# A change to a kernel

A Trainium2 kernel in Tile. Each change is traced through the code before it is run; then its result is given, and at the end why.

## The inputs

From the reference program:

~~~python
kernel_name = 'mk_prb_d2_jaxref_r8_89f004'
~~~

The reference program's inputs, by name, type and shape:

~~~text
L0_attn_x: float32 [2, 1024, 128]
L0_attn_bv_q: float32 [16, 8]
L0_attn_bv_k: float32 [16, 8]
L0_attn_bv_v: float32 [16, 8]
L0_ffn_gw: float32 [128, 32]
L0_ffn_gb: float32 [32]
L0_ffn_w1: float32 [32, 128, 64]
L0_ffn_b1: float32 [32, 64]
L0_ffn_w3: float32 [32, 128, 64]
L0_ffn_b3: float32 [32, 64]
L0_ffn_w2: float32 [32, 64, 128]
L0_ffn_b2: float32 [32, 128]
L0_ffn_sw1: float32 [128, 128]
L0_ffn_sb1: float32 [128]
L0_ffn_sw3: float32 [128, 128]
L0_ffn_sb3: float32 [128]
L0_ffn_sw2: float32 [128, 128]
L0_ffn_sb2: float32 [128]
L1_attn_pos_emb_k: float32 [256, 8]
L1_attn_Wq: float32 [128, 128]
L1_attn_Wk: float32 [128, 128]
L1_attn_Wv: float32 [128, 128]
L1_attn_Wproj: float32 [128, 128]
L1_ffn_gate_w: float32 [16, 128]
L1_ffn_gate_bias: float32 [16]
L1_ffn_gate_proj: float32 [16, 176, 128]
L1_ffn_up_proj: float32 [16, 176, 128]
L1_ffn_down_proj: float32 [16, 128, 176]
L1_ffn_shared_gate_w: float32 [352, 128]
L1_ffn_shared_up_w: float32 [352, 128]
L1_ffn_shared_down_w: float32 [128, 352]
~~~

## The kernel

This version passes the check below. Parts that the changes do not touch are left out, as marked.

~~~python
import math
from contextlib import ExitStack
from functools import partial
import concourse.bass as bass
import concourse.tile as tile
from concourse import mybir
# ... lines 7 to 12 stand in the diff
PSUM = bass.MemoryType.PSUM
DRAM = bass.MemoryType.DRAM
P = 128
D = 128
B = 2
T = 1024
NT = T // P
TB = 512
NB = T // TB
H = 16
HD = D // H
NS = 4
NG = 4
EPS = 1e-5
BIG = 3.0e38
E0, I0, K0, G0, KG0 = 32, 64, 4, 8, 4
E1, I1, K1, G1, KG1 = 16, 176, 4, 4, 2
M0 = E0 * I0 // P
SH1 = 2 * I1
I1H = I1 // 2
WX = 4 * I1H + 2 * D
NBLK = (B * T * K1 + E1 * (P - 1)) // P
NTT = B * NT
NBLK0 = -(-((T * K0 + E0 * (P - 1)) // P) // 4) * 4
NQ0 = NBLK0 // 4
# ... lines 38 to 41 left out
def fused_layers_kernel(ctx: ExitStack, tc: tile.TileContext, a: dict, out: bass.AP):
    nc = tc.nc
    const = ctx.enter_context(tc.tile_pool(name="const", bufs=1))
    l1w = ctx.enter_context(tc.tile_pool(name="w1pool", bufs=1, side="right"))
    moe_pool = tc.tile_pool(name="moe", bufs=2, side="right")
    moe = moe_pool.__enter__()
    dram = ctx.enter_context(tc.tile_pool(name="dram", bufs=1, space=DRAM))
    psum = {}
    def psum_pools(n_big, n_acc, n_ffn, n_sm):
        held = ExitStack()
        for name, n in (("big", n_big), ("acc", n_acc), ("ffn", n_ffn), ("sm", n_sm)):
            if n:
                psum[name] = held.enter_context(tc.tile_pool(name=f"ps_{name}{n_sm}", bufs=n, space=PSUM))
        return held
    def big():
        return psum["big"].tile([P, 2, TB], F32, tag="big", name="big")
    def acc():
        return psum["acc"].tile([P, TB], F32, tag="acc", name="acc")
    def small():
        if "sm" not in psum:
            return big()[:, 0, :]
        return psum["sm"].tile([P, TB], F32, tag="sm", name="sm")
    def quads(t):
        return t.rearrange("p (i c) -> p i c", c=P)
    banks = psum_pools(3, 1, 1, 0)
    early = ctx.enter_context(tc.tile_pool(name="early", bufs=1))
    l0_pool = tc.tile_pool(name="l0", bufs=1)
    l0 = l0_pool.__enter__()
    def load(pool, name, shape, src=None):
        t = pool.tile(shape, F32, tag=name, name=name, bufs=1)
        nc.sync.dma_start(t, a[name] if src is None else src)
        return t
    def load_row(pool, name, n):
        return load(pool, name, [P, n], a[name].partition_broadcast(P))
    xs = [l0.tile([P, NT, D], F32, tag=f"x{b}", name=f"x{b}") for b in range(B)]
    for b, q in ((0, 0), (0, 1), (1, None)):
        t = slice(0, NT) if q is None else slice(4 * q, 4 * q + 4)
        nc.sync.dma_start(xs[b][:, t, :], a["x"][b].rearrange("(i p) d -> p i d", p=P)[:, t, :])
    bvq = load(const, "bv_q", [P, 1])
    bvk = load(const, "bv_k", [P, 1])
# ... lines 82 to 92 stand in the diff
    sw3 = load(l0, "sw3", [P, D])
    sb3 = load(l0, "sb3", [P, 1])
    sw2 = load(l0, "sw2", [P, D])
    sb2 = load(l0, "sb2", [P, 1])
    gate_w = load(l1w, "gate_w", [P, E1])
    gate_b = load_row(l1w, "gate_b", E1)
    sgw = load(moe, "sgw", [P, SH1])
    suw = load(moe, "suw", [P, SH1])
    sdw = moe.tile([P, 3, D], F32, tag="sdw", name="sdw", bufs=1)
    nc.sync.dma_start(sdw[:, 0:2, :], a["sdw"][0:256, :].rearrange("(m p) d -> p m d", p=P))
    nc.sync.dma_start(sdw[0:SH1 - 256, 2, :], a["sdw"][256:SH1, :])
    wq = load(const, "wq", [P, D])
    wk = load(const, "wk", [P, D])
    wv = load(const, "wv", [P, D])
    wp = load(const, "wp", [P, D])
    pos = const.tile([P, 2 * RAD], F32, tag="pos", name="pos")
    for m in range(H):
        nc.sync.dma_start(pos[m * HD:(m + 1) * HD, :], a["posT"])
    ident = const.tile([P, P], F32, tag="ident", name="ident")
    make_identity(nc, ident)
    mask = const.tile([P, NS], F32, tag="mask", name="mask")
    nc.vector.tensor_reduce(
        mask, ident.rearrange("p (r s d) -> p s r d", r=NG, s=NS), AX.XY, ALU.add
    )
    def sign(src, name):
        pos_ = const.tile([P, 1], F32, tag=name + "p", name=name + "p")
        neg_ = const.tile([P, 1], F32, tag=name + "n", name=name + "n")
        sg = const.tile([P, 1], F32, tag=name + "s", name=name + "s")
        nc.vector.tensor_scalar(pos_, src, 0.0, None, ALU.is_gt)
        nc.vector.tensor_scalar(neg_, src, 0.0, None, ALU.is_lt)
        nc.vector.tensor_sub(sg, pos_, neg_)
        return sg
    sq, sk, sv = sign(bvq, "sq"), sign(bvk, "sk"), sign(bvv, "sv")
    sqk = const.tile([P, 1], F32, tag="sqk", name="sqk")
    nc.vector.tensor_mul(sqk, sq, sk)
    mqk = const.tile([P, NS], F32, tag="mqk", name="mqk")
    nc.vector.tensor_scalar(mqk, mask, sqk, None, ALU.mult)
    msv = const.tile([P, NS], F32, tag="msv", name="msv")
    nc.vector.tensor_scalar(msv, mask, sv, None, ALU.mult)
    posd = const.tile([P, 2 * RAD], F32, tag="posd", name="posd")
# ... lines 133 to 136 left out
    is_aux = const.tile([P, NS], F32, tag="is_aux", name="is_aux")
    not_aux = const.tile([P, NS], F32, tag="not_aux", name="not_aux")
    pick = const.tile([P, D], F32, tag="pick", name="pick")
    for s in range(NS):
        rows = ident.rearrange("p (r c) -> p r c", r=NG)[:, :, aux[s]:aux[s] + 1]
        nc.vector.tensor_reduce(is_aux[:, s:s + 1], rows, AX.XY, ALU.add)
# ... lines 143 to 146 left out
    nc.vector.tensor_scalar(not_aux, is_aux, -1.0, 1.0, ALU.mult, ALU.add)
    k_add = const.tile([P, 2, NS], F32, tag="k_add", name="k_add")
    for i, col in enumerate((lo_col, hi_col)):
        nc.vector.tensor_scalar(k_add[:, i, :], not_aux, col, None, ALU.mult)
# ... lines 151 to 153 left out
    rev = const.tile([P, E0], F32, tag="rev", name="rev")
# ... lines 155 to 163 left out
    nc.gpsimd.affine_select(out=lower, in_=lower, pattern=[[1, E1], [-1, E1]], compare_op=ALU.is_ge,
                            fill=0.0, base=-1, channel_multiplier=0)
    filled = l1w.tile([P, NTT], F32, tag="filled", name="filled")
    nc.gpsimd.iota(filled, [[P, NTT]], base=0, channel_multiplier=0, allow_small_or_imprecise_dtypes=True)
    block_no = l1w.tile([P, NBLK], F32, tag="block_no", name="block_no")
    nc.gpsimd.iota(block_no, [[1, NBLK]], base=0, channel_multiplier=0, allow_small_or_imprecise_dtypes=True)
    zeros = const.tile([P, D], F32, tag="zeros", name="zeros")
    nc.gpsimd.memset(zeros, 0.0)
    twice = l0.tile([M0, 2], F32, tag="twice", name="twice")
    nc.gpsimd.iota(twice, [[1, 2]], base=0, channel_multiplier=2, allow_small_or_imprecise_dtypes=True)
    def layernorm(x, xn, pool, tiles=range(NT)):
        st = pool.tile([P, NT, 6], F32, tag="ln_st", name="ln_st")
        mv = pool.tile([P, NT, 2], F32, tag="ln_mv", name="ln_mv")
        for i in tiles:
# ... lines 178 to 194 stand in the diff
                ALU.subtract, ALU.mult,
            )
    def transpose_tokens(xn, xT, blocks=range(NB)):
        for q in blocks:
            ps = quads(small())
            for i in range(4):
                t = 4 * q + i
                nc.tensor.transpose(ps[:, i, :], xn[:, t * D:(t + 1) * D], ident)
            dst = quads(xT[:, q * TB:(q + 1) * TB])
            if q % 2:
                nc.scalar.copy(dst, ps)
            else:
                nc.vector.tensor_copy(dst, ps)
    def spread(col, n):
        return col.unsqueeze(2).to_broadcast([P, col.shape[1], n])
    def top_k(work, n_rows, n, k, pool, tag, each=None):
# ... lines 211 to 214 left out
        for j in range(k):
# ... lines 216 to 218 left out
            nc.vector.tensor_tensor(eq, eq, order, ALU.mult)
# ... lines 220 to 230 left out
            if j < k - 1:
                nc.vector.scalar_tensor_tensor(work, one, -BIG, work, ALU.mult, ALU.add)
# ... lines 233 to 264 left out
    def gate_logits(xT, w, n):
        ps = small()[:, 0:NT * n].rearrange("p (t n) -> p t n", n=n)
# ... lines 267 to 269 left out
    def keep_rows(eng, dst, y, rows, first):
        if first:
            eng.tensor_scalar(dst, y, rows, None, ALU.mult)
        else:
            eng.scalar_tensor_tensor(dst, y, rows, dst, ALU.mult, ALU.add)
    units, opened, closed, last_exp = [], [], [0], {}
    later = []
    def ffn_block(parts, xT, tok, yT, bias_mm, out_bias):
        held = {}
        for i, part in enumerate(parts):
            units.append((part, xT, tok, held, i == 0, i == len(parts) - 1, yT, bias_mm, out_bias))
    def open_unit(weigh=nc.gpsimd):
        (m, wa, wb, w2m, ba, bb, rows), xT, tok = units[len(opened)][:3]
        if rows is not None:
            cb = moe.tile([P, TB], F32, tag="cb", name="cb", bufs=3)
            for lo, hi, src in rows:
                nc.sync.dma_start(cb[lo:hi, :], src[tok:tok + TB].partition_broadcast(hi - lo))
        hh = big()
        nc.tensor.matmul(hh[0:m, 0, :], wa, xT, start=True, stop=True)
        nc.tensor.matmul(hh[0:m, 1, :], wb, xT, start=True, stop=True)
        sg = moe.tile([P, TB], F32, tag="sg", name="sg")
        t = moe.tile([P, TB], F32, tag="t", name="t")
        h = moe.tile([P, TB], F32, tag="h", name="h", bufs=4)
# ... lines 293 to 301 stand in the diff
            nc.vector.scalar_tensor_tensor(h[0:m], hh[0:m, 1, :], bb, t[0:m], ALU.add, ALU.mult)
        if rows is not None:
            weigh.tensor_mul(h[0:m], h[0:m], cb[0:m])
        opened.append(h)
    def close_unit():
        (m, _, _, w2m, _, _, _), _, _, held, first, last, yT, bias_mm, out_bias = units[closed[0]]
        h = opened[closed[0]]
        opened[closed[0]] = None
        closed[0] += 1
        if first:
            held["y"] = psum["ffn"].tile([P, TB], F32, tag="ffn", name="ffn")
        y = held["y"]
        nc.tensor.matmul(y, w2m, h[0:m], start=first, stop=last and bias_mm is None)
        if last:
            yT = yT()
            if bias_mm is not None:
                nc.tensor.matmul(y, bias_mm[0], bias_mm[1], start=False, stop=True)
            if out_bias is not None:
                nc.vector.tensor_scalar(yT, y, out_bias, None, ALU.add)
            else:
                nc.scalar.copy(yT, y)
# ... lines 323 to 326 left out
    slots0_x = dram.tile([NBLK0 * P, D], F32, tag="slots0_x", name="slots0_x")
    slots0_y = dram.tile([NBLK0 * P, D], F32, tag="slots0_y", name="slots0_y")
    cw0_rows = dram.tile([E0, T], F32, tag="cw0", name="cw0")
    xn0, xT0, cwT0 = {}, {}, {}
    U32 = mybir.dt.uint32
    def regroup0(i):
        by_row = wx0.rearrange("(e p) w -> p e w", p=P)
        if i < 2:
            nc.sync.dma_start(by_row[:, :, P + i * I0:P + (i + 1) * I0],
                              a[("w1", "w3")[i]].rearrange("p (e w) -> p e w", e=E0))
        else:
            lo, c = ((0, slice(0, P)), (I0, slice(2 * P, 3 * P)))[i - 2]
            nc.sync.dma_start(wx0.rearrange("(e p) w -> e p w", p=P)[:, lo:lo + I0, c],
                              a["w2"].rearrange("(e p) d -> e p d", p=I0))
            nc.sync.dma_start(by_row[I0 - lo:P - lo, :, c], zeros[0:I0].unsqueeze(1).to_broadcast([I0, E0, D]))
# ... lines 342 to 347 left out
    def normed0(b, tiles):
        if b not in xn0:
            xn0[b] = l0.tile([P, T], F32, tag=f"xn{b}", name=f"xn{b}")
        layernorm(xs[b], xn0[b], l0, tiles)
    def turned0(b, blocks):
        if b not in xT0:
            xT0[b] = l0.tile([P, T], F32, tag=f"xT{b}", name=f"xT{b}")
        transpose_tokens(xn0[b], xT0[b], blocks)
    cw_of = {}
    def gate0(b):
        ps = gate_logits(xT0[b], gw, E0)
# ... lines 359 to 361 left out
        nc.vector.tensor_tensor(sc, ps, gb.unsqueeze(1).to_broadcast([P, NT, E0]), ALU.add)
# ... lines 363 to 366 left out
        nc.vector.tensor_reduce(red, sc, AX.X, ALU.add)
        nc.vector.reciprocal(red, red)
        nc.vector.tensor_tensor(sc, sc, spread(red, E0), ALU.mult)
# ... lines 370 to 377 left out
        nc.vector.tensor_scalar(less, keep, -1.0, BIG, ALU.add, ALU.mult)
        wide = [P, NT, G0, E0 // G0]
        s4, w4 = (t.rearrange("p t (g m) -> p t g m", g=G0) for t in (sc, work[:, :, 0:E0]))
        nc.vector.tensor_tensor(w4, s4, keep.unsqueeze(3).to_broadcast(wide), ALU.mult)
        nc.vector.tensor_tensor(w4, w4, less.unsqueeze(3).to_broadcast(wide), ALU.add)
        yield
        if b == 0:
# ... lines 385 to 388 left out
            nc.vector.scalar_tensor_tensor(cw, rest[:, :, 0:E0], GONE, sc, ALU.is_equal, ALU.mult)
# ... lines 390 to 400 left out
            nc.vector.tensor_tensor(chosen0[j], number.unsqueeze(1).to_broadcast([P, NT, E0]),
                                    spread(which[:, :, j], E0), ALU.is_equal)
            if j % 2:
                yield
        nc.vector.tensor_add(some0, chosen0[0], chosen0[1])
        nc.vector.tensor_add(some0, some0, chosen0[2])
        yield
        nc.vector.tensor_add(some0, some0, chosen0[3])
        cw = cw_of[b] = l0.tile([P, NT, E0], F32, tag="cw", name="cw")
        nc.vector.tensor_mul(cw, some0, sc)
    chosen0 = [l0.tile([P, NT, E0], F32, tag=f"chosen0{j}", name=f"chosen0{j}") for j in range(K0)]
    some0 = l0.tile([P, NT, E0], F32, tag="some0", name="some0")
    share0 = moe.tile([P, NT, K0], F32, tag="share0", name="share0", bufs=1)
# ... lines 414 to 426 stand in the diff
        for q in range(NB):
            ps = quads(small())
            for i in range(4):
                nc.tensor.transpose(ps[0:E0, i, :], cw_of[b][:, 4 * q + i, :], ident)
            nc.vector.tensor_copy(quads(cwT0[b][:, q * TB:(q + 1) * TB]), ps[0:E0])
        if b == 0:
            nc.sync.dma_start(cw0_rows, cwT0[b])
    def counted0(b):
        ps = small()
        some = some0.rearrange("p t e -> p (t e)")
        for i, m in enumerate((ahead, ones)):
            nc.tensor.matmul(ps[:, i * NT * E0:(i + 1) * NT * E0], m, some, start=True, stop=True)
        counted[b] = [l0.tile([P, NT, E0], F32, tag=n, name="counted") for n in ("sc", "work")]
        for i, t in enumerate(counted[b]):
            nc.vector.tensor_copy(t.rearrange("p t e -> p (t e)"), ps[:, i * NT * E0:(i + 1) * NT * E0])
    def sort0(b):
        yield
        rank, in_tile = counted[b]
        at = l0.tile([P, NT, E0], F32, tag="rest", name="at0")
# ... lines 446 to 456 left out
        nc.vector.tensor_reduce(n_blk, full, AX.X, ALU.add)
# ... lines 458 to 467 left out
        nc.vector.tensor_scalar(first, first, float(P), None, ALU.mult)
        nc.vector.tensor_tensor(at, at, first.unsqueeze(1).to_broadcast([P, NT, E0]), ALU.add)
        yield
        slot = l0.tile([P, NT, K0], F32, tag="slot0f", name="slot0f")
        for j in range(K0):
            nc.vector.tensor_mul(some0, chosen0[j], at)
            nc.vector.tensor_reduce(slot[:, :, j], some0, AX.X, ALU.add)
            yield
        nc.vector.tensor_copy(slot0, slot)
        row = l0.tile([P, NBLK0], F32, tag="row0f", name="row0f")
        for lo in range(0, NBLK0, NT):
            nc.vector.tensor_tensor(rank, end.unsqueeze(1).to_broadcast([P, NT, E0]),
                                    spread(block_no[:, lo:lo + NT], E0), ALU.is_le)
            nc.vector.tensor_reduce(row[:, lo:lo + NT], rank, AX.X, ALU.add)
            if lo // NT % 2:
                yield
        nc.vector.tensor_scalar(row, row, float(E0 - 1), None, ALU.min)
        nc.vector.tensor_scalar(row0, row[0:1, :], float(P), None, ALU.mult)
        hot[b] = l0.tile([M0, 2, NBLK0], F32, tag="hot", name="hot")
        for i in range(2):
            nc.vector.tensor_scalar(hot[b][:, i, :], row[0:M0, :], twice[:, i:i + 1], None, ALU.is_equal)
    def biased0(b):
        ps = small()
        for m in range(2):
# ... lines 492 to 498 stand in the diff
    scatters0 = []
    def scatter0(b, i):
        t, j = i // K0, i % K0
        d = nc.gpsimd.indirect_dma_start(
            slots0_x[:, :], bass.IndirectOffsetOnAxis(ap=slot0[:, t, j:j + 1], axis=0),
            xn0[b][:, t * D:(t + 1) * D], None
        )
        tc.declare_no_dep(d.ins, group="scatters0", reason="every choice has a slot of its own")
        tc.add_to_no_dep_group("scatters0", d.ins)
        scatters0.append(d.ins.name)
# ... lines 509 to 520 stand in the diff
                mybir.DependencyClass.Sync, mybir.DependencyReason.DATA), reason="any slot")
        for k, row in enumerate(rows):
# ... lines 523 to 529 stand in the diff
        quad_xT[g] = moe.tile([P, 4, P], F32, tag="sg", name="bxT0")
        nc.vector.tensor_copy(quad_xT[g], ps)
    def hidden0(g):
        ps = psum["ffn"].tile([P, TB], F32, tag="ffn", name="hidden").rearrange("p (m j c) -> p m j c", m=2, j=2)
        w, xT = quad_w[g], quad_xT.pop(g)
        for j in range(2):
            for m in range(2):
                for h in range(2):
                    c = (1 - h) * P + m * I0
                    nc.tensor.matmul(ps[I0 * h:I0 * (h + 1), m, j, :], w[:, 2 * j + h, c:c + I0],
                                     xT[:, 2 * j + h, :], start=True, stop=True)
        t = moe.tile([P, 4, P], F32, tag="h", name="bh0", bufs=4)
        sg, quad_h[g] = t[:, 0:2, :], t[:, 2:4, :]
        for j in range(2):
            ba, bb = (bias0[:, m, 2 * g + j:2 * g + j + 1] for m in range(2))
            e = nc.scalar.activation(sg[:, j, :], ps[:, 0, j, :], AF.Sigmoid, bias=ba)
            last_exp["name"] = e.ins.name
            nc.vector.scalar_tensor_tensor(sg[:, j, :], ps[:, 0, j, :], ba, sg[:, j, :], ALU.add, ALU.mult)
            nc.vector.scalar_tensor_tensor(quad_h[g][:, j, :], ps[:, 1, j, :], bb, sg[:, j, :], ALU.add, ALU.mult)
    def outputs0(g):
        ps = small()
# ... lines 551 to 555 left out
        y = moe.tile([P, 4, P], F32, tag="cb", name="by0", bufs=3)
        nc.scalar.copy(y, quads(ps))
        nc.sync.dma_start(slots0_y[4 * g * P:4 * (g + 1) * P, :].rearrange("(i p) d -> p i d", p=P), y)
    fetched0 = {}
    def gather0(b, i):
        t, j = i // K0, i % K0
        y = moe.tile([P, D], F32, tag="got0", name="got0", bufs=6)
        d = nc.gpsimd.indirect_dma_start(
            y, None, slots0_y[:, :], bass.IndirectOffsetOnAxis(ap=slot0[:, t, j:j + 1], axis=0)
        )
        paced(d)
        fetched0[b, i] = y
    def gathered0(b, i):
        t, j = i // K0, i % K0
        x = xs[b][:, t, :]
# ... lines 571 to 577 stand in the diff
        def output(q):
            yT0[b, q] = moe.tile([P, TB], F32, tag="yT", name="yT")
            return yT0[b, q]
        for q in range(NB):
            ffn_block(parts, xT0[b][:, q * TB:(q + 1) * TB], q * TB, partial(output, q),
                      (b2, cwT0[b][:, q * TB:(q + 1) * TB]), sb2)
    attn0, yT0, masked, y_of, at_of = {}, {}, {}, {}, {}
    steps0 = [(b, s, q, kt) for b in range(B) for s in range(NS) for q in range(NB)
              for kt in range(4 * (q + 1))]
    def scores0(i):
        b, s, q, kt = steps0[i]
        if kt == 0:
            if q == 0:
                masked[b, s] = l0.tile([P, T], F32, tag="qm", name="qm", bufs=2)
            c = slice(q * TB, (q + 1) * TB)
            nc.vector.tensor_scalar(masked[b, s][:, c], xT0[b][:, c], mqk[:, s:s + 1], None, ALU.mult)
            if s == q == 0:
                attn0[b] = l0.tile([P, T], F32, tag="attn", name="attn")
        off = max(0, kt * P - q * TB)
        halves = [big(), big()]
        for r in (2, 3, 0, 1):
            g = slice(32 * r, 32 * r + 32)
            nc.tensor.matmul(
                halves[r // 2][:, r % 2, off:TB], xT0[b][g, kt * P:(kt + 1) * P],
                masked[b, s][g, q * TB + off:(q + 1) * TB], start=True, stop=True,
            )
        at = l0.tile([P, NG, TB], F32, tag="at", name="at", bufs=2)
# ... lines 605 to 613 left out
            )
        at_of[i] = at
    def values0(i):
        b, s, q, kt = steps0[i]
        off = max(0, kt * P - q * TB)
        last = 4 * (q + 1) - 1
        if kt == 0:
            y_of[b, s, q] = acc()
        y, at = y_of[b, s, q], at_of.pop(i)
        for r in range(NG):
            nc.tensor.matmul(
                y[32 * r:32 * r + 32, off:TB], xn0[b][:, kt * P + 32 * r:kt * P + 32 * r + 32],
                at[:, r, off:TB], start=(kt == 0), stop=(kt == last),
            )
# ... lines 628 to 639 stand in the diff
            nc.vector.tensor_add(x2s[b][:, 4 * q:4 * q + 4, :], xs[b][:, 4 * q:4 * q + 4, :], ps)
    def normed1(b, tiles=range(NT)):
# ... lines 642 to 650 stand in the diff
        ps = gate_logits(xT1[b], gate_w, E1)
        sc = l1w.tile([P, NT, E1], F32, tag="sc", name="sc1")
        sf = l1w.tile([P, NT, E1], F32, tag="sf", name="sf1")
        red = l1w.tile([P, NT], F32, tag="red", name="red1")
        nc.scalar.activation(sc, ps, AF.Sigmoid)
        nc.vector.tensor_tensor(sf, sc, gate_b.unsqueeze(1).to_broadcast([P, NT, E1]), ALU.add)
        keep = yield from top_groups(sf, E1, G1, KG1, l1w, "g1")
        wide = [P, NT * G1, E1 // G1]
        kw = keep.rearrange("p t g -> p (t g)").unsqueeze(2).to_broadcast(wide)
        s4 = sf.rearrange("p t (g m) -> p (t g) m", g=G1)
        nc.vector.tensor_tensor(s4, s4, kw, ALU.mult)
        mine = slice(b * NT, (b + 1) * NT)
        yield from top_k(sf, NT, E1, K1, l1w, "e1", [t[:, mine, :] for t in chosen])
        for j in range(K1):
            nc.vector.tensor_mul(sf, chosen[j][:, mine, :], sc)
            nc.vector.tensor_reduce(share[:, mine, j], sf, AX.X, ALU.add)
            yield
        nc.vector.tensor_reduce(red, share[:, mine, :], AX.X, ALU.add)
        nc.vector.tensor_scalar(red, red, 1e-20, None, ALU.add)
        nc.vector.reciprocal(red, red)
        nc.vector.tensor_tensor(share[:, mine, :], share[:, mine, :], spread(red, K1), ALU.mult)
    slot_of = l1w.tile([P, NTT, K1], U32, tag="slot_of", name="slot_of")
    weight_row = l1w.tile([1, NBLK], U32, tag="weight_row", name="weight_row")
    def sort1():
        wide = [P, NTT, E1]
        some = l1w.tile(wide, F32, tag="some", name="some")
        at = l1w.tile(wide, F32, tag="at", name="at1")
        count = l1w.tile([P, 4, E1], F32, tag="count", name="count")
        n_tok, n_blk, start_, end_ = (count[:, i, :] for i in range(4))
        slot = l1w.tile([P, NTT, K1], F32, tag="slot", name="slot")
# ... lines 681 to 685 left out
        ps = small()
# ... lines 687 to 699 left out
        nc.vector.tensor_reduce(n_blk, some, AX.X, ALU.add)
        yield
        nc.vector.tensor_tensor(some, lower, n_blk.unsqueeze(1).to_broadcast(by_e), ALU.mult)
        nc.vector.tensor_reduce(start_, some, AX.X, ALU.add)
        nc.vector.tensor_add(end_, start_, n_blk)
        nc.vector.tensor_scalar(start_, start_, float(P), None, ALU.mult)
        yield
        nc.vector.tensor_tensor(at, at, start_.unsqueeze(1).to_broadcast(wide), ALU.add)
        for j in range(K1):
            nc.vector.tensor_mul(some, chosen[j], at)
            nc.vector.tensor_reduce(slot[:, :, j], some, AX.X, ALU.add)
# ... lines 711 to 713 left out
        for lo in range(0, NBLK, NTT):
# ... lines 715 to 718 left out
            nc.vector.tensor_reduce(row[:, lo:lo + n], some[:, 0:n, :], AX.X, ALU.add)
            yield
        nc.vector.tensor_scalar(row, row, float(E1 - 1), float(P), ALU.min, ALU.mult)
# ... lines 722 to 737 left out
    def scatter(i):
        t, j = i // K1, i % K1
        x = xn1[t // NT][:, (t % NT) * D:(t % NT + 1) * D]
# ... lines 741 to 743 left out
        tc.declare_no_dep(d.ins, group="scatters", reason="every choice has a slot of its own")
        tc.add_to_no_dep_group("scatters", d.ins)
        scatters.append(d.ins.name)
# ... lines 747 to 755 left out
    def gathered(i):
        t, j = i // K1, i % K1
        x = x2s[t // NT][:, t % NT, :]
        y = fetched.pop(i)
        nc.gpsimd.tensor_scalar(y, y, share[:, t, j:j + 1], None, ALU.mult)
# ... lines 761 to 763 left out
    def result(b, q):
        (nc.sync if b else nc.gpsimd).dma_start(out[b, q * TB:(q + 1) * TB, :].rearrange("(i p) d -> p i d", p=P),
                          x2s[b][:, 4 * q:4 * q + 4, :])
    held = {}
    block_w, block_x, block_xT, block_h, block_y, first_row = {}, {}, {}, {}, {}, {}
    def fetch_w(i):
        if i >= NBLK:
            return
        if i % 6 < 4:
            t = const.tile([P, T], F32, tag=("xn10", "xn11", "xT10", "xT11")[i % 6], name="blockw")
        else:
            t = held["p"][i % 2][:, 0:T]
        if i % 4 == 0:
            n = min(4, NBLK - i)
            _, rows = nc.values_load_multi_w_load_instructions(
# ... lines 779 to 784 left out
    def fetch_x(g):
# ... lines 786 to 788 left out
        if g < 2:
            t = quads(pools["late"].tile([P, TB], F32, tag=("x0", "yu")[g], name="bx"))
        else:
            t = quads(held["p"][0][:, T + TB * (g % 2):T + TB * (g % 2 + 1)])
# ... lines 793 to 799 left out
    def turn_x(g):
# ... lines 801 to 803 left out
        ps = quads(small())
# ... lines 805 to 807 left out
        t = quads(held["p"][1][:, T + TB * (g % 2):T + TB * (g % 2 + 1)])
        nc.scalar.copy(t[:, 0:n, :], ps[:, 0:n, :])
        block_xT[g] = t
    def hidden(i):
        w, xT = block_w[i], block_xT[i // 4][:, i % 4, :]
        ps = quads(small())[0:I1H]
        for j in range(4):
            nc.tensor.matmul(ps[:, j, :], w[:, j * I1H:(j + 1) * I1H], xT, start=True, stop=True)
        sg = w[0:I1H, WX:WX + 2 * P].rearrange("p (i c) -> p i c", c=P)
        h = pools["late"].tile([P, 2, P], F32, tag="bh", name="bh", bufs=3)[0:I1H]
        nc.scalar.activation(sg, ps[:, 0:2, :], AF.Sigmoid)
        nc.vector.tensor_mul(sg, ps[:, 0:2, :], sg)
        nc.vector.tensor_mul(h, ps[:, 2:4, :], sg)
        block_h[i] = h
    def outputs(i):
        g, n = i // 4, min(4, NBLK - i // 4 * 4)
        if i % 4 == 0:
            block_y[g] = quads(small())
        ps, h, w = block_y[g], block_h.pop(i), block_w.pop(i)
# ... lines 827 to 829 left out
        if i % 4 == n - 1:
            t = quads(pools["late"].tile([P, TB], F32, tag="yu", name="by"))
            nc.scalar.copy(t[:, 0:n, :], ps[:, 0:n, :])
# ... lines 833 to 835 left out
    def experts():
        held["p"] = [pools["late"].tile([P, NG * TB], F32, tag="p", name="room", bufs=2) for _ in range(2)]
# ... lines 838 to 850 left out
    def folded1(b, q):
        ps = quads(small())
        for i in range(4):
            nc.tensor.transpose(ps[:, i, :], yT1[b, q][:, i * P:(i + 1) * P], ident)
        x = x2s[b][:, 4 * q:4 * q + 4, :]
        nc.vector.tensor_add(x, x, ps)
    def blocks1(b, blocks=range(NB)):
        parts = []
        for m in range(3):
            n = min(P, SH1 - m * P)
            parts.append((n, sgw[:, m * P:m * P + n], suw[:, m * P:m * P + n], sdw[0:n, m, :], None, None, None))
        def output(q):
            yT1[b, q] = moe.tile([P, TB], F32, tag="yT", name="yT")
            later.append([2, folded1, (b, q)])
            return yT1[b, q]
        for q in blocks:
            ffn_block(parts, xT1[b][:, q * TB:(q + 1) * TB], None, partial(output, q), None, None)
    groups = [(b, s, q) for b in range(B) for s in range(NS) for q in range(NB)]
    LEAD = 10
    full, head, near, qa, negmax, yacc, probs = {}, {}, {}, {}, {}, {}, {}
    attn = {}
    pools = {}
    N_BOUNCE = 10
# ... lines 874 to 879 stand in the diff
                nc.gpsimd.memset(t, 0.0)
                negmax[s, i] = t
    def bounce_rows(i):
        t = dram.tile([NG, P, W], F32, tag=f"bounce{i}", name=f"bounce{i}")
        for r in range(NG):
            nc.sync.dma_start(t[r, :, 0:P - 1], zeros[:, 0:P - 1])
        bounces.append(t)
    def four_banks():
        if "sm" in psum:
            return [small() for _ in range(NG)]
        pairs = [big(), big()]
        return [pairs[r // 2][:, r % 2, :] for r in range(NG)]
    def rows_of(r):
        return slice(32 * r, 32 * r + 32)
    def projections(b):
        qf = early.tile([P, T], F32, tag="qf", name="qf")
        kf = early.tile([P, T], F32, tag="kf", name="kf")
        v = early.tile([P, NT, D], F32, tag="vf", name="vf")
        for q in range(NB):
            c = slice(q * TB, (q + 1) * TB)
            ps = small()
            nc.tensor.matmul(ps, wq, xT1[b][:, c], start=True, stop=True)
            nc.scalar.mul(qf[:, c], ps, 1.0 / math.sqrt(HD))
            ps = small()
            nc.tensor.matmul(ps, wk, xT1[b][:, c], start=True, stop=True)
            nc.scalar.copy(kf[:, c], ps)
            ps = quads(small())
            for i in range(4):
                t = q * TB + i * P
                nc.tensor.matmul(ps[:, i, :], xT1[b][:, t:t + P], wv, start=True, stop=True)
            nc.scalar.copy(v[:, 4 * q:4 * q + 4, :], ps)
        full[b] = qf, kf, v
    def queries(b, s):
        qs = early.tile([P, T], F32, tag="qs", name="qs", bufs=2)
        nc.vector.tensor_scalar(qs, full[b][0], mask[:, s:s + 1], None, ALU.mult)
        head[b, s] = (qs,)
    def operands(b, s):
        l1 = pools["l1"]
        _, kf, v = full[b]
        ks = []
        for i, name in enumerate(("kls", "khs")):
            t = l1.tile([P, T], F32, tag=name, name=name, bufs=2)
            nc.gpsimd.tensor_scalar(t, kf, not_aux[:, s:s + 1], k_add[:, i, s:s + 1], ALU.mult, ALU.add)
            ks.append(t)
# ... lines 924 to 929 left out
    def by_position(n, pair):
        b, s, q = groups[n]
        qs = head[b, s][0]
        ps = [t.rearrange("p (j w) -> p j w", j=2) for t in four_banks()]
# ... lines 934 to 940 left out
        for r in range(NG):
            nc.scalar.copy(rel[:, :, r, 0:2 * RAD], ps[r])
# ... lines 943 to 961 left out
    def positions(n, pair):
        by_position(n, pair)
# ... lines 964 to 968 left out
    def scan(n, i, half):
        b, s, q = groups[n]
        l1 = pools["l1"]
        qs, kl, kh, _ = head[b, s]
        qt = 4 * q + i
        ps = four_banks()
# ... lines 975 to 990 left out
        for k0, k1, close in pieces:
            slot = len(used)
            used.append(slot)
            for r in range(NG):
                part = ps[r][:, (k0 - lo) * P:(k1 - lo) * P]
                if close:
                    junk = l1.tile([P, NEAR], F32, tag="junk", name="junk")
                    w0 = (k0 - (qt - 1)) * P
                    nc.vector.tensor_tensor_reduce(
                        junk[:, 0:(k1 - k0) * P], part, near[n, i][:, r, w0:w0 + (k1 - k0) * P],
                        1.0, -BIG, ALU.add, ALU.max, mx[:, r, slot:slot + 1],
# ... lines 1002 to 1007 left out
    def augment(n):
        b, s, q = groups[n]
        ps = small()
# ... lines 1011 to 1017 left out
    def scores(n, kt):
        b, s, q = groups[n]
        _, kl, kh, _ = head[b, s]
        ps = [small() for _ in range(NG)]
# ... lines 1022 to 1055 left out
    def unload(n):
        b, s, q = groups[n]
        late = pools["late"]
        if s == q == 0:
            attn[b] = [late.tile([P, T], F32, tag=name, name=name) for name in ("attn1", "sums")]
        yu = late.tile([P, TB], F32, tag="yu", name="yu")
        nc.scalar.copy(yu, yacc[n])
        for dst, rows in zip(attn[b], (mask, is_aux)):
            keep_rows(nc.vector, dst[:, q * TB:(q + 1) * TB], yu, rows[:, s:s + 1], s == 0)
    def finish(b, q):
        y, sums = attn[b]
        for i in range(4):
            c = slice(q * TB + i * P, q * TB + (i + 1) * P)
            ps = small()
            nc.tensor.matmul(ps[:, 0:P], pick, sums[:, c], start=True, stop=True)
            inv = pools["late"].tile([P, P], F32, tag="inv", name="inv", bufs=2)
            nc.vector.reciprocal(inv, ps[:, 0:P])
            nc.vector.tensor_mul(y[:, c], y[:, c], inv)
    def project(b, q):
        y = attn[b][0]
        ps = quads(small())
        for i in range(4):
            c = slice(q * TB + i * P, q * TB + (i + 1) * P)
            nc.tensor.matmul(ps[:, i, :], y[:, c], wp, start=True, stop=True)
        x = x2s[b][:, 4 * q:4 * q + 4, :]
        nc.vector.tensor_add(x, x, ps)
        if b:
            result(b, q)
    begin = {}
    def at_step(t, f, *args):
        begin.setdefault(t, []).append((f, args))
    for n, (b, s, q) in enumerate(groups):
        t0 = 8 * n - LEAD
        if q == 0:
            if s == 0:
                at_step(t0 - 8, projections, b)
            at_step(t0 - 7, queries, b, s)
# ... lines 1093 to 1099 stand in the diff
        extra.setdefault((c, slot), []).append((f, args))
    def one_part(gen):
        next(gen, None)
    MID, END = 1, 2
    FIRST, LAST = range(NT // 2), range(NT // 2, NT)
    def every(c0, gen, per):
        for n in range(20):
            at(c0 + int(n / per), one_part, gen, slot=MID)
    at(0, normed0, 0, FIRST)
    at(0, turned0, 0, (0,))
    at(1, normed0, 0, LAST)
    at(3, turned0, 0, (1,))
    every(4, gate0(0), 1.75)
# ... lines 1113 to 1121 stand in the diff
        at(16 + 3 * i, regroup0, i)
    at(13, normed0, 1, FIRST)
    at(14, normed0, 1, LAST)
    at(15, turned0, 1, (0,), slot=END)
    at(16, turned0, 1, (1,), slot=END)
# ... lines 1127 to 1140 stand in the diff
        at(c - 1, turn0, g, slot=END)
# ... lines 1142 to 1155 stand in the diff
        at(30 + N_BOUNCE + i, clear, i)
    for i in range(4):
        at(62 + 4 * i, regroup, i)
# ... lines 1159 to 1194 stand in the diff
    def events(c, slot):
        for f, args in extra.get((c, slot), ()):
            f(*args)
    with tc.manual_schedule(engines={mybir.EngineType.PE}):
        for c in range(max(extra)[0] + 1):
            events(c, 0)
            if c < N_ATT:
                scores0(c)
            events(c, MID)
            if 0 < c <= N_ATT:
                values0(c - 1)
            events(c, END)
            for entry in list(later):
                entry[0] -= 1
# ... lines 1209 to 1211 left out
        for _, f, args in later:
# ... lines 1213 to 1227 left out
    def beside(t, f, *args):
        aside.setdefault(t, []).append((f, args))
    def routing():
        yield from gate1(1)
        yield from sort1()
    route = routing()
    def route_on(last=False):
        for _ in route:
# ... lines 1236 to 1249 left out
    with tc.manual_schedule(engines={mybir.EngineType.PE}):
        near_by(1, 1)
        for t in range(N_STEPS + 1):
# ... lines 1253 to 1256 left out
            for f, args in before:
                if f is not positions:
# ... lines 1259 to 1270 left out
            for f, args in before:
                if f is positions:
# ... lines 1273 to 1289 left out
def kernel(**inputs):
# ... lines 1291 to 1295 left out
    laid = {
# ... lines 1297 to 1302 left out
        "w1": g[f0 + "w1"].transpose(1, 0, 2).reshape(D, E0 * I0),
        "b1": g[f0 + "b1"].reshape(M0, P).T,
        "w3": g[f0 + "w3"].transpose(1, 0, 2).reshape(D, E0 * I0),
        "b3": g[f0 + "b3"].reshape(M0, P).T,
        "w2": g[f0 + "w2"].reshape(E0 * I0, D),
# ... lines 1308 to 1314 left out
        "posT": g["L1_attn_pos_emb_k"].T,
        "wq": g["L1_attn_Wq"].T,
        "wk": g["L1_attn_Wk"].T,
        "wv": g["L1_attn_Wv"].T,
        "wp": g["L1_attn_Wproj"].T,
        "gate_w": g[f1 + "gate_w"].T,
        "gate_b": g[f1 + "gate_bias"],
        "gproj": g[f1 + "gate_proj"].reshape(E1 * I1, D).T,
        "uproj": g[f1 + "up_proj"].reshape(E1 * I1, D).T,
        "dproj": g[f1 + "down_proj"].transpose(0, 2, 1).reshape(E1 * I1, D),
        "sgw": g[f1 + "shared_gate_w"].T,
        "suw": g[f1 + "shared_up_w"].T,
        "sdw": g[f1 + "shared_down_w"].T,
# ... lines 1328 to 1336 left out
    out = nc.dram_tensor("out_0_dram", (B, T, D), F32, kind="ExternalOutput").ap()
# ... lines 1338 to 1341 left out
~~~

## The check

Each version is built for the chip and then run in the instruction-level simulator with its race detector on. The run must end, and the outputs must be finite and agree with the reference within bounds. A version can fail by a data race, a semaphore race, a deadlock, NaN or inf, wrong values, a read of memory that it has not written, or a refusal by the build. The simulator fills memory that was never written with NaN and refuses most reads of bytes that still belong to an earlier tile. Tile gives a tile its slot at its first write; tiles of one tag take their slots in the order in which the code first writes them, while other ready work may be reordered; a deadlock over slots is found when the kernel is built.

## Change 1, to the kernel above

~~~diff
--- before.py
+++ after.py
@@ -7,6 +7,7 @@
 from concourse.masks import make_identity
 from concourse._compat import with_exitstack
 F32 = mybir.dt.float32
+I32 = mybir.dt.int32
 AF = mybir.ActivationFunctionType
 ALU = mybir.AluOpType
 AX = mybir.AxisListType
@@ -82,11 +83,12 @@
     bvv = load(const, "bv_v", [P, 1])
     gw = load(l0, "gw", [P, E0])
     gb = load_row(l0, "gb", E0)
-    w1 = load(l0, "w1", [P, E0 * I0])
-    w3 = load(l0, "w3", [P, E0 * I0])
+    w1, w3 = ([load(l0, f"{n}{i}", [P, E0 * I0 // 2], a[n][:, i * E0 * I0 // 2:(i + 1) * E0 * I0 // 2])
+               for i in range(2)] for n in ("w1", "w3"))
     b1 = load(l0, "b1", [P, M0])
     b3 = load(l0, "b3", [P, M0])
-    w2 = load(l0, "w2", [P, M0, D], a["w2"].rearrange("(m p) d -> p m d", p=P))
+    w2 = [load(l0, f"w2{i}", [P, M0 // 2, D], a["w2"].rearrange("(m p) d -> p m d", p=P)[:, i * M0 // 2:(i + 1) * M0 // 2])
+          for i in range(2)]
     b2 = load(l0, "b2", [E0, D])
     sw1 = load(l0, "sw1", [P, D])
     sb1 = load(l0, "sb1", [P, 1])
@@ -178,17 +180,18 @@
             nc.vector.bn_stats(st[:, i, :], x[:, i, :])
             nc.vector.bn_aggr(mv[:, i, :], st[:, i, :])
         var = pool.tile([P, NT], F32, tag="ln_var", name="ln_var")
-        root = pool.tile([P, NT], F32, tag="ln_root", name="ln_root")
         t = pool.tile([P, NT], F32, tag="ln_t", name="ln_t")
         rstd = pool.tile([P, NT], F32, tag="ln_rstd", name="ln_rstd")
         c = slice(tiles[0], tiles[-1] + 1)
         nc.vector.tensor_scalar(var[:, c], mv[:, c, 1], EPS, None, ALU.add)
-        nc.scalar.activation(root[:, c], var[:, c], AF.Sqrt)
-        nc.vector.reciprocal(t[:, c], root[:, c])
-        nc.vector.tensor_mul(t[:, c], t[:, c], var[:, c])
-        nc.vector.tensor_add(t[:, c], t[:, c], root[:, c])
-        nc.vector.tensor_scalar(t[:, c], t[:, c], 0.5, None, ALU.mult)
-        nc.vector.reciprocal(rstd[:, c], t[:, c])
+        bits = t.bitcast(I32)[:, c]
+        nc.vector.tensor_scalar(bits, var.bitcast(I32)[:, c], 1, None, ALU.arith_shift_right)
+        nc.vector.tensor_scalar(rstd.bitcast(I32)[:, c], bits, -1.0, float(0x5F3759DF), ALU.mult, ALU.add)
+        for _ in range(3):
+            nc.vector.tensor_mul(t[:, c], rstd[:, c], rstd[:, c])
+            nc.vector.tensor_mul(t[:, c], t[:, c], var[:, c])
+            nc.vector.tensor_scalar(t[:, c], t[:, c], -0.5, 1.5, ALU.mult, ALU.add)
+            nc.vector.tensor_mul(rstd[:, c], rstd[:, c], t[:, c])
         for i in tiles:
             nc.vector.tensor_scalar(
                 xn[:, i * D:(i + 1) * D], x[:, i, :], mv[:, i, 0:1], rstd[:, i:i + 1],
@@ -293,9 +296,10 @@
         if ba is None:
             e = nc.scalar.activation(sg[0:m], hh[0:m, 0, :], AF.Sigmoid)
             last_exp["name"] = e.ins.name
-            nc.scalar.copy(t[0:m], hh[0:m, 1, :])
+            if weigh is nc.gpsimd:
+                nc.scalar.copy(t[0:m], hh[0:m, 1, :])
             nc.vector.tensor_mul(sg[0:m], hh[0:m, 0, :], sg[0:m])
-            nc.gpsimd.tensor_mul(h[0:m], t[0:m], sg[0:m])
+            weigh.tensor_mul(h[0:m], t[0:m] if weigh is nc.gpsimd else hh[0:m, 1, :], sg[0:m])
         else:
             nc.scalar.activation(sg[0:m], hh[0:m, 0, :], AF.Sigmoid, bias=ba)
             nc.vector.scalar_tensor_tensor(t[0:m], hh[0:m, 0, :], ba, sg[0:m], ALU.add, ALU.mult)
@@ -414,13 +418,14 @@
     slot0 = moe.tile([P, NT, K0], U32, tag="slot0", name="slot0", bufs=1)
     row0 = l0.tile([1, NBLK0], U32, tag="row0", name="row0")
     bias0 = l0.tile([P, 2, NBLK0 // 2], F32, tag="bias0", name="bias0")
+    b13 = []
     def turned_biases():
         t = l0.tile([M0, 2, P], F32, tag="b13", name="b13")
         ps = quads(small())
         for i, bias in enumerate((b1, b3)):
             nc.tensor.transpose(ps[0:M0, i, :], bias, ident)
         nc.vector.tensor_copy(t, ps[0:M0, 0:2, :])
-        return t
+        b13.append(t)
     counted, hot = {}, {}
     def weights_turned0(b):
         cwT0[b] = l0.tile([E0, T], F32, tag="cwT", name="cwT")
@@ -492,7 +497,7 @@
             for h in range(2):
                 for i in range(2):
                     nc.tensor.matmul(
-                        ps[I0 * h:I0 * (h + 1), m * NBLK0 // 2:(m + 1) * NBLK0 // 2], b13[:, m, I0 * i:I0 * (i + 1)],
+                        ps[I0 * h:I0 * (h + 1), m * NBLK0 // 2:(m + 1) * NBLK0 // 2], b13[0][:, m, I0 * i:I0 * (i + 1)],
                         hot[b][:, i, :].rearrange("p (j h) -> p h j", h=2)[:, h, :], start=(i == 0), stop=(i == 1),
                     )
         nc.vector.tensor_copy(bias0.rearrange("p m j -> p (m j)"), ps[:, 0:NBLK0])
@@ -509,12 +514,13 @@
         paced(d)
     quad_w, quad_x, quad_xT, quad_h = {}, {}, {}, {}
     def fetch0(g):
-        w = l0.tile([P, 4, 2 * P], F32, tag=("w1", "w3", "w2")[g % 3], name="bw0")
+        w = l0.tile([P, 4, 2 * P], F32, tag=("w10", "w11", "w30", "w31", "w20", "w21")[g % 6], name="bw0")
         _, rows = nc.values_load_multi_w_load_instructions(
             row0[0:1, 4 * g:4 * g + 4], engines=[mybir.EngineType.SP], min_val=0, max_val=(E0 - 1) * P,
             skip_runtime_bounds_check_because="no more than the last expert's by the minimum above",
         )
-        x = moe.tile([P, 4, P], F32, tag="t", name="bx0")
+        pool, tag = ((moe, "t"), (moe, "t"), (l0, "xn0"), (l0, "xT0"))[g % 4]
+        x = pool.tile([P, 4, P], F32, tag=tag, name="bx0")
         d = nc.sync.dma_start(x, slots0_x[4 * g * P:4 * (g + 1) * P, :].rearrange("(i p) d -> p i d", p=P))
         for name in scatters0:
             tc.add_manual_dep(d.ins, name, mybir.DependencyInfo(
@@ -523,7 +529,7 @@
             nc.sync.dma_start(w[:, k, :], wx0[bass.ds(row, P), k % 2 * P:(k % 2 + 2) * P])
         quad_w[g], quad_x[g] = w, x
     def turn0(g):
-        ps = quads(psum["ffn"].tile([P, TB], F32, tag="ffn", name="turn"))
+        ps = quads(small())
         x = quad_x.pop(g)
         for i in range(4):
             nc.tensor.transpose(ps[:, i, :], x[:, i, :], ident)
@@ -571,7 +577,7 @@
         nc.vector.scalar_tensor_tensor(x, fetched0.pop((b, i)), share0[:, t, j:j + 1], x, ALU.mult, ALU.add)
     def blocks0(b):
         parts = [
-            (P, w1[:, m * P:(m + 1) * P], w3[:, m * P:(m + 1) * P], w2[:, m, :], b1[:, m:m + 1],
+            (P, *(w[2 * m // M0][:, m * P % T:m * P % T + P] for w in (w1, w3)), w2[2 * m // M0][:, m % (M0 // 2), :], b1[:, m:m + 1],
              b3[:, m:m + 1], [(0, I0, cw0_rows[2 * m]), (I0, P, cw0_rows[2 * m + 1])])
             for m in range(M0) if b == 0
         ] + [(P, sw1, sw3, sw2, sb1, sb3, None)]
@@ -628,12 +634,13 @@
         if kt == last:
             keep_rows(nc.vector, attn0[b][:, q * TB:(q + 1) * TB], y, msv[:, s:s + 1], s == 0)
     x2s, xT1, xn1 = {}, {}, {}
-    def added0(b):
-        for q in range(NB):
+    def added0(b, blocks=range(NB)):
+        for q in blocks:
             nc.gpsimd.tensor_add(yT0[b, q], yT0[b, q], attn0[b][:, q * TB:(q + 1) * TB])
-    def merged0(b):
-        x2s[b] = const.tile([P, NT, D], F32, tag=f"x2{b}", name=f"x2{b}")
-        for q in range(NB):
+    def merged0(b, blocks):
+        if b not in x2s:
+            x2s[b] = const.tile([P, NT, D], F32, tag=f"x2{b}", name=f"x2{b}")
+        for q in blocks:
             ps = quads(small())
             for i in range(4):
                 nc.tensor.transpose(ps[:, i, :], yT0[b, q][:, i * P:(i + 1) * P], ident)
@@ -642,9 +649,10 @@
         if b not in xn1:
             xn1[b] = const.tile([P, T], F32, tag=f"xn1{b}", name="xn1")
         layernorm(x2s[b], xn1[b], moe, tiles)
-    def turned1(b):
-        xT1[b] = const.tile([P, T], F32, tag=f"xT1{b}", name=f"xT1{b}")
-        transpose_tokens(xn1[b], xT1[b])
+    def turned1(b, blocks=range(NB)):
+        if b not in xT1:
+            xT1[b] = const.tile([P, T], F32, tag=f"xT1{b}", name=f"xT1{b}")
+        transpose_tokens(xn1[b], xT1[b], blocks)
     chosen = [l1w.tile([P, NTT, E1], F32, tag=f"chosen{j}", name=f"chosen{j}") for j in range(K1)]
     share = l1w.tile([P, NTT, K1], F32, tag="share", name="share")
     def gate1(b):
@@ -874,6 +882,7 @@
     bounces = []
     def opened1():
         pools["l1"] = ctx.enter_context(tc.tile_pool(name="l1", bufs=1))
+    def cleared1():
         for s in range(NS):
             for i in range(4):
                 t = pools["l1"].tile([P, D], F32, tag=f"negmax{s}{i}", name=f"negmax{s}{i}")
@@ -1093,7 +1102,6 @@
             at_step(t0 - 7, operands, b, s)
         for pair in range(2):
             at_step(8 * n - 15 + 5 * pair, positions, n, pair)
-    b13 = turned_biases()
     N_ATT = len(steps0)
     extra = {}
     def at(c, f, *args, slot=0):
@@ -1113,9 +1121,12 @@
     U0, HALF = 13, NB * (M0 + 1)
     at(12, weights_turned0, 0)
     at(U0, blocks0, 0)
+    QUADS = 57
+    SPAN = QUADS - 6 - U0
     for i in range(HALF):
-        at(U0 + i, open_unit, nc.gpsimd if U0 + i < 30 else nc.vector, slot=MID)
-        at(U0 + 2 + i, close_unit, slot=END)
+        c = U0 + i * SPAN // HALF
+        at(c, open_unit, nc.gpsimd if c < 30 else nc.vector, slot=MID)
+        at(c + 2, close_unit, slot=END)
     for i in range(NBLK0 // 8):
         at(10 + i, clear0, i)
     for i in range(4):
@@ -1127,14 +1138,14 @@
     every(17, gate0(1), 2)
     at(25, counted0, 1, slot=MID)
     every(26, sort0(1), 2)
-    at(33, biased0, 1, slot=MID)
+    at(32, turned_biases, slot=MID)
+    at(34, biased0, 1, slot=MID)
     for i in range(NT * K0):
         at(33 + 5 * i // 9, scatter0, 1, i, slot=END)
-    QUADS = 54
-    at(49, weights_turned0, 1, slot=END)
+    at(55, weights_turned0, 1, slot=END)
     for g in range(NQ0):
         c = QUADS + 3 * g // 2
-        at(c - 3, fetch0, g, slot=END)
+        at(c - 5, fetch0, g, slot=END)
         at(c, hidden0, g, slot=MID)
         if g:
             at(c, outputs0, g - 1, slot=END)
@@ -1142,14 +1153,14 @@
     DONE = QUADS + 3 * (NQ0 - 1) // 2 + 1
     at(DONE, outputs0, NQ0 - 1, slot=END)
     for i in range(NT * K0):
-        at(DONE + 2 + i // 2, gather0, 1, i, slot=END)
-        at(DONE + 4 + i // 2, gathered0, 1, i, slot=END)
-    at(50, added0, 0)
-    at(51, merged0, 0, slot=END)
-    at(53, normed1, 0, FIRST)
-    at(55, normed1, 0, LAST)
-    at(58, turned1, 0, slot=END)
-    every(60, gate1(0), 1)
+        at(DONE + 1 + i // 2, gather0, 1, i, slot=END)
+        at(DONE + 2 + i // 2, gathered0, 1, i, slot=END)
+    at(56, added0, 0)
+    at(57, merged0, 0, (0, 1), slot=END)
+    at(58, normed1, 0, FIRST)
+    at(60, normed1, 0, LAST)
+    at(62, turned1, 0, slot=END)
+    every(63, gate1(0), 1)
     for i in range(N_BOUNCE):
         at(30 + i, bounce_rows, i)
     for i in range(-(-NBLK // 4)):
@@ -1159,36 +1170,43 @@
     at(DONE, blocks1, 0, (0,))
     at(DONE, blocks0, 1)
     at(DONE, blocks1, 0, (1,))
-    at(DONE + 2, projections, 0, slot=MID)
-    at(DONE + 2, queries, 0, 0, slot=END)
+    for i in range(8):
+        c = DONE + 1 + 2 * i
+        at(c, open_unit, nc.vector, slot=MID)
+        at(c + 2, close_unit, slot=END)
+    at(DONE - 4, projections, 0, slot=MID)
+    at(DONE - 2, queries, 0, 0, slot=END)
     for i in range(3):
-        at(DONE + 7 + 3 * i, by_position, i // 2, i % 2, slot=END)
-    for i in range(5):
-        at(DONE + 4 + 3 * i, open_unit, slot=MID)
-        at(DONE + 6 + 3 * i, close_unit, slot=END)
-    at(N_ATT, open_unit, slot=MID)
-    at(N_ATT + 1, added0, 1)
-    at(N_ATT + 1, open_unit, slot=MID)
-    at(N_ATT + 2, merged0, 1)
-    at(N_ATT + 2, close_unit)
-    at(N_ATT + 2, open_unit)
+        at(DONE + 2 + 4 * i, by_position, i // 2, i % 2, slot=END)
+    at(90, added0, 1, (0,))
+    at(91, merged0, 1, (0,), slot=END)
+    at(92, normed1, 1, FIRST)
+    at(94, turned1, 1, (0,), slot=END)
+    at(95, blocks1, 1, (0,))
+    at(N_ATT + 1, added0, 1, (1,))
+    at(N_ATT + 1, open_unit, nc.vector, slot=MID)
+    at(N_ATT + 2, merged0, 1, (1,))
+    at(N_ATT + 2, normed1, 1, LAST)
+    at(N_ATT + 2, open_unit, nc.gpsimd, slot=MID)
     at(N_ATT + 3, lambda: l0_pool.__exit__(None, None, None))
     at(N_ATT + 3, opened1)
     for n, pair in ((0, 0), (0, 1), (1, 0)):
         at(N_ATT + 3, near_by, n, pair)
     at(N_ATT + 3, operands, 0, 0)
+    at(N_ATT + 3, cleared1)
     at(N_ATT + 3, close_unit)
-    at(N_ATT + 3, normed1, 1)
-    at(N_ATT + 4, close_unit)
+    at(N_ATT + 3, open_unit, nc.gpsimd)
+    at(N_ATT + 4, close_unit, slot=END)
+    at(N_ATT + 4, turned1, 1, (1,), slot=MID)
+    at(N_ATT + 5, blocks1, 1, (1,))
+    at(N_ATT + 5, close_unit, slot=END)
     SCAN = N_ATT + 5
     for m in range(LEAD):
         at(SCAN + m, scan, m // 8, m % 8 // 2, m % 2, slot=END)
     at(SCAN + 1, by_position, 1, 1, slot=MID)
-    at(SCAN + 2, turned1, 1, slot=MID)
-    at(SCAN + 3, blocks1, 1)
-    for i in range(6):
-        at(SCAN + 3 + i, open_unit, slot=MID)
-        at(SCAN + 5 + i, close_unit, slot=END)
+    for i in range(3):
+        at(SCAN + 1 + 2 * i, open_unit, nc.gpsimd, slot=MID)
+        at(SCAN + 3 + 2 * i, close_unit, slot=END)
     at(SCAN + 4, queries, 0, 1)
     at(SCAN + 4, operands, 0, 1)
     at(SCAN + 8, augment, 0, slot=MID)
~~~

### Trace

1. Hunks in order.
   - I32 is named.
   - w1, w3 and w2 become two l0 tiles each: tags w10, w11, w30, w31, w20, w21.
   - `layernorm` drops `ln_root` and takes an integer seed plus three Newton steps on `t` and `rstd`.
   - `open_unit` without bias may run on VectorE straight from PSUM.
   - `turned_biases` fills a list `b13`; `biased0` reads `b13[0]`.
   - `fetch0` uses six weight tags and puts x in moe "t" or in l0 "xn0"/"xT0".
   - `turn0` moves from PSUM ffn to `small()`.
   - `blocks0` indexes the halves.
   - `added0`, `merged0` and `turned1` take blocks.
   - `opened1` is split, giving `cleared1`.
   - The timetable moves: QUADS=57, units spread over SPAN, tail rearranged.

2. Weight halves. E0*I0//2 = 1024 columns and M0//2 = 8, so each half is 4 KiB per partition and the total is unchanged. In `blocks0`, m=0 gives half 0 column 0, m=7 gives half 0 column 896, m=8 gives `2*8//16`=1 and `8*128%1024`=0, and m=15 gives half 1 column 896. The tuple still has seven members. `fetch0` writes [P,4,256] = 1024 floats, the same size as a half.

3. Layernorm arithmetic. The shift reads `var` as int32 and writes int32. The Trainium skill says the bit-vector mode passes raw bits, so the shift is exact. The next op is `-1.0, float(0x5F3759DF), mult, add` on int32 in and out, computed in fp32. Could rounding past 2^24 harm it? Values near 1.6e9 and 5e8 round by up to about 64 units of the last place, a relative seed error near 1e-5, beside the 3 % seed error. Three Newton steps bring 3e-2 to about 2e-3, 4e-6 and then fp32 rounding. Every read is confined to `c`, and each column is written first. That is finite and correct; var is positive through EPS.

4. `open_unit` without bias. With `weigh` VectorE, `tensor_mul(h, hh[.., 1, :], sg)` has one PSUM input, which is legal. With GpSimd, `t` is copied first, so GpSimd sees only SBUF. The test `weigh is nc.gpsimd` needs a stable engine object, which the printed lines do not show; a fresh object at each access would send PSUM to GpSimd. An unwritten `t` takes no slot.

5. Unit timetable. SPAN=57-6-13=38 and HALF=34. i=0 opens at 13 and closes at 15; i=17 opens at 32; i=33 opens at 13+36=49 and closes at 51. At most three h tiles are live, against four buffers.

6. `fetch0` slots, where a PE reader of the old tile behind the first PE instruction that needs the new tile would deadlock. The first fetch is at 52 END, after the last close at 51, so the readers of w10..w21 precede it. NBLK0=64, so NQ0=16. g=2 has c=60 and fetches at 55 into "xn0"; g=3 fetches at 56 into "xT0". xn0[0] and xT0[0] are read by steps 0..47 (values at 48) and by units up to 49. Scatters read xn0[1], under another tag. Reuse: g+6 fetches at c+4, while `outputs0(g)` is at c+2 at the latest; g+4 fetches at c+1, while `turn0(g)` is at c-1. The order 0, 1, 4, 5 on "t" fits two slots. The scatters end at 33+5*31//9=50, before 52, so all their names are in `scatters0` when the manual deps are added.

7. "attn" has one slot. `attn0[1]` is first written by `keep_rows` after step 51, at c=52, while `added0(0)`, the last reader of `attn0[0]`, is now at 56 instead of 50. Is this a slot deadlock? VectorE's write waits for the GpSimd read. PE stalls at c=53 on the single acc bank. The GpSimd add needs `attn0[0]` (values at 48) and yT0[0,1] (closed at 51), both from PE work before the stall. Only PE is under `manual_schedule(engines={mybir.EngineType.PE})`, so the ready GpSimd add may be placed ahead. No cycle forms.

8. "cwT" has one slot. `weights_turned0(1)` is at 55, after the bias matmul at 51. "cw" still holds batch 1's weights, from `gate0(1)`.

9. Biases. `turned_biases` at 32 MID writes b13 before `biased0` at 34; `hot` was already ready at 33 in the old order.

10. PSUM. big holds 3×2 banks, acc one, ffn one. `turn0` takes a big tile evacuated by VectorE; `hidden0` keeps ffn from 57 to 79, between the units ending at 51 and the close at 83. No PE instruction waits for a later one.

11. Tail. DONE=57+22+1=80. Units from DONE: 3+2+3=8, opened 81, 83, ..., 95 and closed 83..97. `blocks1(1,(0,))` at 95 adds three, opened 97, 98, 99 and closed 99, 100, 101. `blocks1(1,(1,))` at 101 adds three, opened 102, 104, 106 and closed 104, 106, 108. 14 opens, 14 closes, each after its registration.

12. yT has two slots. Writes: yT1[0,0] at 87, yT0[1,0] at 89, yT0[1,1] at 91, yT1[0,1] at 97, then 101 and 108. `folded1(0,0)` comes about two rounds after 87, before the write at 91. yT0[1,0] is last read by `merged0` at 91, before 97. yT0[1,1] is last read at 98, before 101. These all close.

13. Batch 1 split. Is q=0 of attn0[1] final at 90? s=3, q=0 is steps 84..87, with values at 88. q=1 ends with values at 96, before `added0` at 97. `gathered0` for t<4 is i≤15, at 82+7=89, before the merge at 91; i=31 is at 97 END, before the merge at 98. `normed1(1, FIRST)` reads tiles 0..3, written at 91; `turned1(1,(0,))` reads the same four. LAST is normalised at 98 and turned at 100.

14. Gather buffers: at most about four got0 tiles are live against six. l0 closes at 99, after its last readers at 98. `cleared1` follows `opened1` and precedes the scans at 101.

15. Layer 1 start. `projections(0)` at 76 follows `turned1(0)` at 62; `queries` at 78 and `by_position` at 82, 86, 90 follow it. The pool of `rel` and the body of `paced` are left out.

16. Weighing. No certain fault was met. The riskiest change is `added0(0)` moved behind the first write of `attn0[1]`; what closes it is that only PE is manual and that the add's inputs end at PE step 51. Smaller risks are the identity test on `nc.gpsimd` and the integer `tensor_scalar` immediates. The forecast is a pass.

Verdict before the run: it passes the check (chance of passing: 74 in 100).

### Result

The version passed the check.

## Why change 1 passed

A near version deadlocked:

~~~text
DeadlockException: Deadlock detected!
Tile qm_3039 (needed by I-3040, InstTensorScalarPtr from kernel.py::599) is waiting for a slot of tag 'qm' (without tag= or offset=, a tile's tag is its name) of pool 'l0' (bufs=2); all of that tag's slots are held by qm_1933, qm_2435.
Tile bx0_2359 (needed by I-2360, InstDMACopy from kernel.py::524) is waiting for a slot of tag 't' of pool 'moe' (bufs=2); all of that tag's slots are held by bx0_2090, bx0_2125.
Tile attn_1935 (needed by I-2078, InstTensorScalarPtr from kernel.py::275) is waiting for a slot of tag 'attn' (without tag= or offset=, a tile's tag is its name) of pool 'l0' (bufs=1); all of that tag's slots are held by attn_299.
[cut]
~~~

From that version to this one:

~~~diff
--- before.py
+++ after.py
@@ -530,5 +530,5 @@
         quad_w[g], quad_x[g] = w, x
     def turn0(g):
-        ps = quads(psum["ffn"].tile([P, TB], F32, tag="ffn", name="turn"))
+        ps = quads(small())
         x = quad_x.pop(g)
         for i in range(4):
@@ -1123,5 +1123,5 @@
     at(U0, blocks0, 0)
     QUADS = 57
-    SPAN = QUADS - 4 - U0
+    SPAN = QUADS - 6 - U0
     for i in range(HALF):
         c = U0 + i * SPAN // HALF
@@ -1154,6 +1154,6 @@
     at(DONE, outputs0, NQ0 - 1, slot=END)
     for i in range(NT * K0):
-        at(DONE + 2 + i // 2, gather0, 1, i, slot=END)
-        at(DONE + 4 + i // 2, gathered0, 1, i, slot=END)
+        at(DONE + 1 + i // 2, gather0, 1, i, slot=END)
+        at(DONE + 2 + i // 2, gathered0, 1, i, slot=END)
     at(56, added0, 0)
     at(57, merged0, 0, (0, 1), slot=END)
~~~

The tightest place is the single "attn" slot. `attn0[1]` is first written by `keep_rows` after step 51, in round 52. That write waits until `added0(0)` has read `attn0[0]`, and the add needs `yT0[0, 1]`, made by the last `close_unit` of batch 0. `values0(52)`, in round 53 ahead of the END slot, needs the one acc bank, which the waiting `keep_rows` still has to read. PE order is manual, so that close must come before `values0(52)`.

`SPAN = QUADS - 6 - U0` gives 38: the last unit opens at 13 + 33*38//34 = 49 and closes at 51. With `QUADS - 4 - U0`, SPAN is 40, the open falls at 51 and the close at 53 END, behind the stalled `values0(52)`. The cycle is attn slot, GpSimd add, yT, PE close, acc bank, `keep_rows`.

The message says attn_1935, needed by I-2078, waits while attn_299 holds the slot. The bx0 and qm waits are likely downstream: `turn0` and later attention steps sit behind the stopped PE stream. The slot holders come from the message; the cycle's remaining links are derived from the code. The `turn0` and gather edits are not needed to explain it. SPAN changed alone: not run.

On a chip. No chip run of this version is shown, and a pass in the simulator leaves that open.

The trace in hindsight. The forecast was right. Step 7 decided it, using step 5's close at 51: it named the late `added0(0)`, the single "attn" slot, the PE stall at round 53 on acc, and the inputs complete before that stall. The near version breaks exactly that condition. The pass settles step 4's doubt about `weigh is nc.gpsimd`, as far as the build and simulator show, and step 3's integer seed within the check's bounds. Step 15 left `rel` and `paced` open because their lines are not printed; step 12's "about two rounds" for `folded1` rests on a loop partly left out.

To carry over. When a retimed Tile schedule moves the last reader of a one-slot tile behind the next tile's first write, check that every PE instruction feeding that reader precedes the first PE instruction that the waiting write blocks, here through the single acc bank.
